# A change to a kernel

A Trainium2 kernel in Tile for eight cores. Each change is traced through the code before it is run; then its result is given, and at the end why.

## The inputs

From the reference program:

~~~python
kernel_name = 'mk_pixart_resid_d1_seqx_r4_dd5409'
~~~

The reference program's inputs, by name, type and shape, before any split over the cores:

~~~text
x: bfloat16 [8, 256, 256]
cond_1024: bfloat16 [8, 256]
ctx_1024: bfloat16 [8, 256, 256]
L0_xcond_q_mu: bfloat16 [1, 1, 256]
L0_xcond_q_logsig: bfloat16 [1, 1, 256]
L0_xcond_lnkv_g: bfloat16 [256]
L0_xcond_lnkv_b: bfloat16 [256]
L0_xcond_lnq_g: bfloat16 [256]
L0_xcond_lnq_b: bfloat16 [256]
L0_xcond_lnm_g: bfloat16 [256]
L0_xcond_lnm_b: bfloat16 [256]
L0_xcond_lnp_g: bfloat16 [256]
L0_xcond_lnp_b: bfloat16 [256]
L0_xcond_wk: bfloat16 [256, 256]
L0_xcond_bk: bfloat16 [256]
L0_xcond_wv: bfloat16 [256, 256]
L0_xcond_bv: bfloat16 [256]
L0_xcond_wq: bfloat16 [256, 256]
L0_xcond_bq: bfloat16 [256]
L0_xcond_wu: bfloat16 [256, 256]
L0_xcond_bu: bfloat16 [256]
L0_xcond_w1: bfloat16 [256, 256]
L0_xcond_b1: bfloat16 [256]
L0_xcond_w2: bfloat16 [256, 256]
L0_xcond_b2: bfloat16 [256]
L0_ffn_W_fc: bfloat16 [1024, 256]
L0_ffn_ln_w: bfloat16 [1024]
L0_ffn_ln_b: bfloat16 [1024]
L0_ffn_W_proj: bfloat16 [256, 1024]
~~~

## The kernel

This version passes the check below.

~~~python
import contextlib
import math
import concourse.bass as bass
import concourse.tile as tile
from concourse import mybir
from concourse.replica_groups import get_dma_mask_from_physical
from concourse.libnrt import PhysicalAddress, logical_to_physical_core_id
BF = mybir.dt.bfloat16
F32 = mybir.dt.float32
ALU = mybir.AluOpType
ACT = mybir.ActivationFunctionType
AX = mybir.AxisListType
ENG = mybir.EngineType
X = "L0_xcond_"
D = 256
H = 1024
LN_EPS = 1e-5
EXP_SET = "natural_log_exp_and_others"
VA = ["q_logsig", "q_mu", "lnkv_g", "lnkv_b", "bk"]
VB = ["bv", "bu", "lnp_b", "lnp_g", "lnm_g", "lnm_b", "b1", "b2", "cond"]
def _bf16_floor(v):
    m, e = math.frexp(v)
    return math.ldexp(math.floor(m * 256) / 256, e)
EPS_A = _bf16_floor(math.sqrt(D * LN_EPS))
EPS_B = math.sqrt(D * LN_EPS - EPS_A * EPS_A)
EPS_HI = _bf16_floor(LN_EPS)
EPS_LO = LN_EPS - EPS_HI
def input_shard_spec():
    b = ("core_a", "core_b", "hbm")
    return {"x": (b, None, None), "cond_1024": (b, None), "ctx_1024": (b, None, None)}
def kernel(tc, ins, outs):
    nc = tc.nc
    V, S, T, G = nc.vector, nc.scalar, nc.tensor, nc.gpsimd
    out = outs[0]
    with contextlib.ExitStack() as es:
        sb = es.enter_context(tc.sbuf_pool(name="sb", bufs=1))
        wk_ = es.enter_context(tc.sbuf_pool(name="work", bufs=2))
        ps = es.enter_context(tc.psum_pool(name="ps", bufs=1))
        recv = [sb.tile([128, 8, D], BF, name=f"recv{c}") for c in range(2)]
        def bank(tag, shape, dt=F32, name=None):
            return ps.tile(shape, dt, tag=tag, name=name or tag)
        def pc(ap):
            return ap.rearrange("(c p) d -> p c d", p=128)
        def load(q, name, ap, shape):
            t = sb.tile(shape, BF, name=name)
            q.dma_start(out=t[:], in_=ap)
            return t
        def w_in(name):
            return pc(ins[X + name][:, :])
        def vrow(q, t, i, n):
            if n == "cond":
                a = ins["cond_1024"][0:1, :]
            elif n.startswith("q_"):
                a = ins[X + n][0, 0:1, :]
            else:
                a = ins[X + n][:].unsqueeze(0)
            q.dma_start(out=t[i:i + 1, :], in_=a)
        vA = sb.tile([len(VA), D], BF, name="vA")
        vB = sb.tile([len(VB), D], BF, name="vB")
        ctx = load(nc.sync, "ctx", pc(ins["ctx_1024"][0]), [128, 2, D])
        x = load(nc.scalar, "x", pc(ins["x"][0]), [128, 2, D])
        wq = load(nc.sync, "wq", w_in("wq"), [128, 2, D])
        wk = load(nc.scalar, "wk", w_in("wk"), [128, 2, D])
        S.preload_act_table_set(EXP_SET)
        vrow(nc.gpsimd, vA, 2, "lnkv_g")
        lnqg = sb.tile([128, 2], BF, name="lnqg")
        nc.sync.dma_start(out=lnqg[:], in_=ins[X + "lnq_g"][:].rearrange("(c p) -> p c", p=128))
        vrow(nc.gpsimd, vA, 3, "lnkv_b")
        vrow(nc.gpsimd, vA, 4, "bk")
        vrow(nc.sync, vA, 0, "q_logsig")
        vrow(nc.sync, vA, 1, "q_mu")
        ident = sb.tile([128, 128], BF, name="ident")
        G.memset(ident[:], 0.0)
        G.affine_select(out=ident[:], in_=ident[:], compare_op=ALU.not_equal, fill=1.0,
                        base=0, pattern=[[-1, 128]], channel_multiplier=1)
        P = sb.tile([128, 2, D], BF, name="P")
        G.memset(P[:], -1.0 / D)
        for c in range(2):
            G.affine_select(out=P[:, c, :], in_=P[:, c, :], compare_op=ALU.not_equal, fill=1.0 - 1.0 / D,
                            base=c * 128, pattern=[[-1, D]], channel_multiplier=1)
        wv = load(nc.sync, "wv", w_in("wv"), [128, 2, D])
        wu = load(nc.sync, "wu", w_in("wu"), [128, 2, D])
        for i, n in enumerate(VB):
            vrow(nc.gpsimd, vB, i, n)
        w1 = load(nc.sync, "w1", w_in("w1"), [128, 2, D])
        w2 = load(nc.sync, "w2", w_in("w2"), [128, 2, D])
        lnv = sb.tile([16, 128], BF, name="lnv")
        nc.gpsimd.dma_start(out=lnv[0:8, :], in_=ins["L0_ffn_ln_w"][:].rearrange("(a b) -> a b", b=128))
        nc.gpsimd.dma_start(out=lnv[8:16, :], in_=ins["L0_ffn_ln_b"][:].rearrange("(a b) -> a b", b=128))
        wfc = load(nc.sync, "wfc", pc(ins["L0_ffn_W_fc"][:, :]), [128, 8, D])
        wpj = load(nc.sync, "wpj", pc(ins["L0_ffn_W_proj"][:, :]), [128, 2, H])
        def const(name, shape, val, dt=BF, eng=G):
            t = sb.tile(shape, dt, name=name)
            eng.memset(t[:], val)
            return t
        man = es.enter_context(contextlib.ExitStack())
        man.enter_context(tc.manual_schedule(engines={ENG.Activation, ENG.PE, ENG.DVE}))
        wz = const("wz", [128, 512], 0.0, BF, V)
        for r in recv:
            V.memset(r[:], 0.0)
        cc = es.enter_context(tc.collective(
            replica_groups=[list(range(8))], shared_outs=[recv[0][:], recv[1][:]], sems=2))
        warm = bank("b2", [128, 512], F32, "warm")
        for _ in range(8):
            T.matmul(warm[:], wz[:, 0:128], wz[:], start=True, stop=True)
        eps_ln = const("eps_ln", [128, 1], LN_EPS, F32, V)
        eps_d = const("eps_d", [128, 1], D * LN_EPS, F32, V)
        phalf = const("phalf", [128, 2], 0.5, F32)
        nhalf = const("nhalf", [128, 2], -0.5, F32)
        onesf = const("onesf", [128, 128], 1.0, F32)
        ones = const("ones", [128, 128], 1.0)
        ones1 = ones[0:1, :]
        eh = const("eh", [128, 1], 1.0 / H)
        ep2 = sb.tile([1, 2], BF, name="ep2")
        G.memset(ep2[:, 0:1], EPS_HI)
        G.memset(ep2[:, 1:2], EPS_LO)
        identf = sb.tile([128, 128], F32, name="identf")
        G.tensor_copy(identf[:], ident[:])
        def power(dst, src, e):
            G.tensor_tensor(out=dst, in0=src, in1=e[:, 0:dst.shape[-1]], op=ALU.pow)
        def stats2(srcs, name):
            st = sb.tile([128, 2, 6], F32, name=f"st_{name}")
            mv = sb.tile([128, 2, 2], F32, name=f"mv_{name}")
            for c in range(2):
                V.bn_stats(out=st[:, c, :], in_=srcs[c])
            for c in range(2):
                V.bn_aggr(out=mv[:, c, :], in_=st[:, c, :])
            return mv
        def rstd2(mv, name, bias, scale=1.0):
            r = sb.tile([128, 2], F32, name=f"r_{name}")
            S.activation(out=r[:], in_=mv[:, :, 1], func=ACT.Ln, bias=bias[:], scale=scale)
            S.activation(out=r[:], in_=r[:], func=ACT.Exp, scale=-0.5)
            return r
        mvc = stats2([ctx[:, 0, :], ctx[:, 1, :]], "ctx")
        rctx = rstd2(mvc, "ctx", eps_ln)
        mvx = stats2([x[:, 0, :], x[:, 1, :]], "x")
        rx = rstd2(mvx, "x", eps_ln)
        xhT_p = bank("b0", [128, 2, D], BF, "xhT_p")
        for c in range(2):
            xh = wk_.tile([128, D], BF, name="xh", tag="xh")
            V.tensor_scalar(out=xh[:], in0=ctx[:, c, :], scalar1=mvc[:, c, 0:1], scalar2=rctx[:, c:c + 1],
                            op0=ALU.subtract, op1=ALU.mult)
            for d in range(2):
                T.transpose(xhT_p[:, d, c * 128:(c + 1) * 128], xh[:, d * 128:(d + 1) * 128], ident[:])
        def transpose_w(w, tag, name):
            p = bank(tag, [128, 2, D], BF, name + "_p")
            for a in range(2):
                for b in range(2):
                    T.transpose(p[:, b, a * 128:(a + 1) * 128], w[:, a, b * 128:(b + 1) * 128], ident[:])
            t = sb.tile([128, 2, D], BF, name=name)
            V.tensor_copy(t[:], p[:])
            return t
        wqg = sb.tile([128, 2, D], BF, name="wqg")
        for c in range(2):
            V.tensor_scalar(out=wqg[:, c, :], in0=wq[:, c, :], scalar1=lnqg[:, c:c + 1], scalar2=256.0,
                            op0=ALU.mult, op1=ALU.mult)
        wqT_p = bank("b2", [128, 2, D], F32, "wqT_p")
        for k in range(2):
            for c in range(2):
                T.matmul(wqT_p[:, k, :], wqg[:, c, k * 128:(k + 1) * 128], P[:, c, :], start=c == 0, stop=c == 1)
        wqT = sb.tile([128, 2, D], BF, name="wqT")
        S.copy(out=wqT[:], in_=wqT_p[:])
        wkT = transpose_w(wk, "b1", "wkT")
        def columns(t, names, tag):
            p = bank(tag, [128, 2, 16], BF, t.name + "col_p")
            n = len(names)
            for d in range(2):
                T.transpose(p[:, d, 0:n], t[:, d * 128:(d + 1) * 128], ident[0:n, 0:n])
            cb = sb.tile([128, 2, n], BF, name=t.name + "colb")
            V.tensor_copy(cb[:], p[:, :, 0:n])
            cf = sb.tile([128, 2, n], F32, name=t.name + "colf")
            V.tensor_copy(cf[:], cb[:])
            return cb, cf
        colA, colAf = columns(vA, VA, "b4")
        colB = colBf = None
        def CB(n, d):
            t, i = (colA, VA.index(n)) if n in VA else (colB, VB.index(n))
            return t[:, d, i:i + 1]
        def C(n, d):
            t, i = (colAf, VA.index(n)) if n in VA else (colBf, VB.index(n))
            return t[:, d, i:i + 1]
        def rowb(psum, n, start, stop):
            t, names = (vA, VA) if n in VA else (vB, VB)
            i = names.index(n)
            T.matmul(psum, ident[0:len(names), i:i + 1].to_broadcast([len(names), 128]), t[:, :], start=start, stop=stop)
        rows_p = bank("b5", [128, 2, D], F32, "rows_p")
        rowb(rows_p[:, 0, :], "q_logsig", True, True)
        rowb(rows_p[:, 1, :], "q_mu", True, True)
        eB = sb.tile([128, D], BF, name="eB")
        S.activation(out=eB[:], in_=rows_p[:, 0, :], func=ACT.Exp)
        s0 = []
        for c in range(2):
            xn = wk_.tile([128, D], BF, name="xn", tag="xn")
            V.tensor_scalar(out=xn[:], in0=x[:, c, :], scalar1=mvx[:, c, 0:1], scalar2=rx[:, c:c + 1],
                            op0=ALU.subtract, op1=ALU.mult)
            V.tensor_tensor(out=xn[:], in0=xn[:], in1=eB[:], op=ALU.mult)
            s = sb.tile([128, D], BF, name=f"s0{c}")
            V.tensor_tensor(out=s[:], in0=xn[:], in1=rows_p[:, 1, :], op=ALU.add)
            s0.append(s)
        def bias_col(w, vec, tag, name):
            p = bank(tag, [128, 2], F32, name + "_p")
            for k in range(2):
                for c in range(2):
                    T.matmul(p[:, k:k + 1], w[:, c, k * 128:(k + 1) * 128], CB("lnkv_b", c), start=c == 0, stop=c == 1)
            t = sb.tile([128, 2], BF, name=name)
            for k in range(2):
                V.tensor_scalar(out=t[:, k:k + 1], in0=p[:, k:k + 1], scalar1=C(vec, k), scalar2=None, op0=ALU.add)
            return t
        bkc = bias_col(wk, "bk", "b4", "bkc")
        xhT = sb.tile([128, 2, D], BF, name="xhT")
        V.tensor_copy(xhT[:], xhT_p[:])
        M_p = bank("b3", [128, 2, D], F32, "M_p")
        for c in range(2):
            for k in range(2):
                T.matmul(M_p[:, c, :], wkT[:, k, c * 128:(c + 1) * 128], wqT[:, k, :], start=k == 0, stop=k == 1)
        M = sb.tile([128, 2, D], BF, name="M")
        S.activation(out=M[:, 0, :], in_=M_p[:, 0, :], func=ACT.Identity, scale=C("lnkv_g", 0))
        V.tensor_scalar(out=M[:, 1, :], in0=M_p[:, 1, :], scalar1=C("lnkv_g", 1), scalar2=None, op0=ALU.mult)
        bA_p = bank("b4", [128, 2], F32, "bA_p")
        for d in range(2):
            for k in range(2):
                T.matmul(bA_p[:, d:d + 1], wqT[:, k, d * 128:(d + 1) * 128], bkc[:, k:k + 1], start=k == 0, stop=k == 1)
        bA = sb.tile([128, 2], F32, name="bA")
        V.tensor_copy(bA[:], bA_p[:])
        mvs = stats2([s0[0][:], s0[1][:]], "s0")
        rs0 = rstd2(mvs, "s0", eps_d, float(D))
        s0T_p = bank("b6", [128, 2, D], BF, "s0T_p")
        s0T = sb.tile([128, 2, D], BF, name="s0T")
        for c in range(2):
            sn = wk_.tile([128, D], BF, name="sn", tag="sn")
            V.tensor_scalar(out=sn[:], in0=s0[c][:], scalar1=mvs[:, c, 0:1], scalar2=rs0[:, c:c + 1],
                            op0=ALU.subtract, op1=ALU.mult)
            for d in range(2):
                T.transpose(s0T_p[:, d, c * 128:(c + 1) * 128], sn[:, d * 128:(d + 1) * 128], ident[:])
        V.tensor_copy(s0T[:], s0T_p[:])
        A_p = bank("b0", [128, 2, D], F32, "A_p")
        for d in range(2):
            for c in range(2):
                T.matmul(A_p[:, d, :], M[:, c, d * 128:(d + 1) * 128], xhT[:, c, :], start=c == 0, stop=c == 1)
        A = sb.tile([128, 2, D], BF, name="A")
        S.activation(out=A[:, 0, :], in_=A_p[:, 0, :], func=ACT.Identity, bias=bA[:, 0:1])
        V.tensor_scalar(out=A[:, 1, :], in0=A_p[:, 1, :], scalar1=bA[:, 1:2], scalar2=None, op0=ALU.add)
        L_p = bank("b7", [128, 2, D], F32, "L_p")
        for n in range(2):
            for d in range(2):
                T.matmul(L_p[:, n, :], A[:, d, n * 128:(n + 1) * 128], s0T[:, d, :], start=d == 0, stop=d == 1)
        wvT = transpose_w(wv, "b1", "wvT")
        colB, colBf = columns(vB, VB, "b4")
        G_p = bank("b2", [128, 2, D], F32, "G_p")
        for d in range(2):
            for k in range(2):
                T.matmul(G_p[:, d, :], wu[:, k, d * 128:(d + 1) * 128], wvT[:, k, :], start=k == 0, stop=k == 1)
        Gt = sb.tile([128, 2, D], BF, name="Gt")
        S.copy(out=Gt[:], in_=G_p[:])
        bvc = bias_col(wv, "bv", "b4", "bvc")
        bvu_p = bank("b4", [128, 2], F32, "bvu_p")
        for d in range(2):
            for k in range(2):
                T.matmul(bvu_p[:, d:d + 1], wu[:, k, d * 128:(d + 1) * 128], bvc[:, k:k + 1], start=k == 0, stop=k == 1)
        bvu = sb.tile([128, 2], BF, name="bvu")
        for d in range(2):
            V.tensor_scalar(out=bvu[:, d:d + 1], in0=bvu_p[:, d:d + 1], scalar1=C("bu", d), scalar2=C("lnp_b", d),
                            op0=ALU.add, op1=ALU.add)
        Wvu_p = bank("b3", [128, 2, D], F32, "Wvu_p")
        for c in range(2):
            for d in range(2):
                T.matmul(Wvu_p[:, c, :], Gt[:, d, c * 128:(c + 1) * 128], P[:, d, :], start=d == 0, stop=d == 1)
        Wvu = sb.tile([128, 2, D], BF, name="Wvu")
        S.activation(out=Wvu[:, 0, :], in_=Wvu_p[:, 0, :], func=ACT.Identity, scale=C("lnkv_g", 0))
        V.tensor_scalar(out=Wvu[:, 1, :], in0=Wvu_p[:, 1, :], scalar1=C("lnkv_g", 1), scalar2=None, op0=ALU.mult)
        VU_p = bank("b1", [128, 2, D], F32, "VU_p")
        for n in range(2):
            for d in range(2):
                T.matmul(VU_p[:, n, :], bvu[:, d:d + 1].to_broadcast([128, 128]), P[:, d, :], start=d == 0, stop=False)
            for c in range(2):
                T.matmul(VU_p[:, n, :], xhT[:, c, n * 128:(n + 1) * 128], Wvu[:, c, :], start=False, stop=c == 1)
        VU1 = sb.tile([128, 2, D + 1], BF, name="VU1")
        G.memset(VU1[:, :, D:D + 1], 1.0)
        S.copy(out=VU1[:, 0, 0:D], in_=VU_p[:, 0, :])
        V.tensor_copy(VU1[:, 1, 0:D], VU_p[:, 1, :])
        bpcB_p = bank("b5", [128, D], F32, "bpcB_p")
        for d in range(2):
            T.matmul(bpcB_p[:], CB("lnp_b", d).to_broadcast([128, 128]), P[:, d, :], start=d == 0, stop=d == 1)
        bpcB = sb.tile([128, D], F32, name="bpcB")
        S.copy(out=bpcB[:], in_=bpcB_p[:])
        prev = []
        for c in range(2):
            pv = wk_.tile([128, D], F32, name=f"prev{c}", tag=f"prev{c}")
            V.scalar_tensor_tensor(out=pv[:], in0=s0[c][:], scalar=mvs[:, c, 0:1], in1=bpcB[:],
                                   op0=ALU.subtract, op1=ALU.subtract)
            prev.append(pv)
        W1s = sb.tile([128, 2, D], BF, name="W1s")
        for c in range(2):
            V.tensor_scalar(out=W1s[:, c, :], in0=w1[:, c, :], scalar1=C("lnm_g", c), scalar2=16.0,
                            op0=ALU.mult, op1=ALU.mult)
        b1B_p = bank("b4", [128, D], F32, "b1B_p")
        for d in range(2):
            T.matmul(b1B_p[:], CB("lnm_b", d).to_broadcast([128, 128]), w1[:, d, :], start=d == 0, stop=False)
        rowb(b1B_p[:], "b1", False, True)
        b1B = sb.tile([128, D], F32, name="b1B")
        S.copy(out=b1B[:], in_=b1B_p[:])
        Ap = sb.tile([128, 2, D], BF, name="Ap")
        Pgs = sb.tile([128, 2, D], BF, name="Pgs")
        for d in range(2):
            V.tensor_scalar(out=Ap[:, d, :], in0=A[:, d, :], scalar1=C("lnp_g", d), scalar2=None, op0=ALU.mult)
            V.tensor_scalar(out=Pgs[:, d, :], in0=P[:, d, :], scalar1=C("lnp_g", d), scalar2=16.0,
                            op0=ALU.mult, op1=ALU.mult)
        w2T = transpose_w(w2, "b5", "w2T")
        cc_p = bank("b4", [128, 2], F32, "cc_p")
        for d in range(2):
            for c in range(2):
                T.matmul(cc_p[:, d:d + 1], P[:, c, d * 128:(d + 1) * 128], CB("lnp_b", c), start=c == 0, stop=c == 1)
        bpc = sb.tile([128, 2], F32, name="bpc")
        V.tensor_copy(bpc[:], cc_p[:])
        gl = sb.tile([128, 2, 2], BF, name="gl")
        bp2 = sb.tile([128, 2], BF, name="bp2")
        for d in range(2):
            V.tensor_scalar(out=gl[:, d, 0:1], in0=C("lnp_g", d), scalar1=bpc[:, d:d + 1], scalar2=32.0 / D,
                            op0=ALU.mult, op1=ALU.mult)
            V.tensor_scalar(out=gl[:, d, 1:2], in0=C("lnp_g", d), scalar1=16.0 / D, scalar2=None, op0=ALU.mult)
            V.tensor_scalar(out=bp2[:, d:d + 1], in0=bpc[:, d:d + 1], scalar1=bpc[:, d:d + 1], scalar2=1.0 / D,
                            op0=ALU.mult, op1=ALU.mult)
        v2_p = bank("b4", [128, 2], F32, "v2_p")
        for d in range(2):
            T.matmul(v2_p[:, 0:1], ones[:], bp2[:, d:d + 1], start=d == 0, stop=d == 1)
        for d in range(2):
            T.matmul(v2_p[:, 1:2], ones[:], CB("lnp_b", d), start=d == 0, stop=d == 1)
        v2e = sb.tile([128, 1], F32, name="v2e")
        V.tensor_scalar(out=v2e[:], in0=v2_p[:, 0:1], scalar1=LN_EPS, scalar2=None, op0=ALU.add)
        mxb = sb.tile([128, 2], F32, name="mxb")
        for c in range(2):
            V.tensor_scalar(out=mxb[:, c:c + 1], in0=v2_p[:, 1:2], scalar1=1.0 / D, scalar2=mvx[:, c, 0:1],
                            op0=ALU.mult, op1=ALU.add)
        glP_p = bank("b4", [128, 2, 2], F32, "glP_p")
        for d in range(2):
            for c in range(2):
                T.matmul(glP_p[:, d, :], P[:, c, d * 128:(d + 1) * 128], gl[:, c, :], start=c == 0, stop=c == 1)
        glP = sb.tile([128, 2, 2], BF, name="glP")
        V.tensor_copy(glP[:], glP_p[:])
        PPg_p = bank("b6", [128, 2, D], F32, "PPg_p")
        for d in range(2):
            for c in range(2):
                T.matmul(PPg_p[:, d, :], P[:, c, d * 128:(d + 1) * 128], Pgs[:, c, :], start=c == 0, stop=c == 1)
        PPg = sb.tile([128, 2, D], BF, name="PPg")
        S.copy(out=PPg[:], in_=PPg_p[:])
        PAp_p = bank("b3", [128, 2, D], F32, "PAp_p")
        for d in range(2):
            for c in range(2):
                T.matmul(PAp_p[:, d, :], P[:, c, d * 128:(d + 1) * 128], Ap[:, c, :], start=c == 0, stop=c == 1)
        PAp = sb.tile([128, 2, D], BF, name="PAp")
        S.copy(out=PAp[:], in_=PAp_p[:])
        def w2_times(rhs, dst, tag, name):
            p = bank(tag, [128, 2, D], F32, name + "_p")
            for j in range(2):
                for d in range(2):
                    T.matmul(p[:, j, :], w2T[:, d, j * 128:(j + 1) * 128], rhs[:, d, :], start=d == 0, stop=d == 1)
            S.copy(out=dst, in_=p[:])
        NY = D + 4
        w2y = sb.tile([128, 2, NY], BF, name="w2y")
        G.memset(w2y[:, :, D:D + 2], 0.0)
        w2_times(P, w2y[:, :, 0:D], "b5", "w2c")
        w2l_p = bank("b4", [128, 2, 2], F32, "w2l_p")
        for j in range(2):
            for d in range(2):
                T.matmul(w2l_p[:, j, :], w2T[:, d, j * 128:(j + 1) * 128], glP[:, d, :], start=d == 0, stop=d == 1)
        V.tensor_copy(w2y[:, :, D + 2:NY], w2l_p[:])
        w2g = sb.tile([128, 2, D], BF, name="w2g")
        w2_times(PPg, w2g[:], "b6", "w2g")
        W2A = sb.tile([128, 2, D], BF, name="W2A")
        w2_times(PAp, W2A[:], "b3", "W2A")
        br_p = bank("b4", [1, NY], F32, "br_p")
        for i, n in enumerate(("b2", "cond")):
            for d in range(2):
                T.matmul(br_p[:, 0:D], CB(n, d), P[:, d, :], start=i == 0 and d == 0, stop=i == 1 and d == 1)
        for i, n in enumerate(("b2", "cond")):
            for d in range(2):
                T.matmul(br_p[:, D + 2:NY], CB(n, d), glP[:, d, :], start=i == 0 and d == 0, stop=i == 1 and d == 1)
        ybr = sb.tile([1, NY], BF, name="ybr")
        V.memset(ybr[:, D:D + 1], EPS_A)
        V.memset(ybr[:, D + 1:D + 2], EPS_B)
        V.tensor_copy(ybr[:, 0:D], br_p[:, 0:D])
        V.tensor_copy(ybr[:, D + 2:NY], br_p[:, D + 2:NY])
        gr_p = bank("b5", [1, 2, D], F32, "gr_p")
        for c in range(2):
            for i, n in enumerate(("b2", "cond")):
                for d in range(2):
                    T.matmul(gr_p[:, c, :], CB(n, d), PPg[:, d, :], start=i == 0 and d == 0, stop=i == 1 and d == 1)
        ygr = sb.tile([1, 2, D], BF, name="ygr")
        V.tensor_copy(ygr[:], gr_p[:])
        bl_p = bank("b4", [128, 2], F32, "bl_p")
        for n_ in range(2):
            for i, n in enumerate(("b2", "cond")):
                for d in range(2):
                    T.matmul(bl_p[:, n_:n_ + 1], PAp[:, d, n_ * 128:(n_ + 1) * 128], CB(n, d),
                             start=i == 0 and d == 0, stop=i == 1 and d == 1)
        bl = sb.tile([128, 2], F32, name="bl")
        V.tensor_copy(bl[:], bl_p[:])
        cB_p = bank("b6", [128, D], F32, "cB_p")
        for d in range(2):
            T.matmul(cB_p[:], CB("lnp_b", d).to_broadcast([128, 128]), A[:, d, :], start=d == 0, stop=d == 1)
        cBh = sb.tile([128, D], BF, name="cBh")
        S.mul(out=cBh[:], in_=cB_p[:], mul=1.0 / 16)
        cBl = sb.tile([128, D], BF, name="cBl")
        V.scalar_tensor_tensor(out=cBl[:], in0=cB_p[:], scalar=1.0 / 16, in1=cBh[:], op0=ALU.mult, op1=ALU.subtract)
        xbc = sb.tile([128, 2, D], F32, name="xbc")
        for c in range(2):
            V.scalar_tensor_tensor(out=xbc[:, c, :], in0=x[:, c, :], scalar=mvx[:, c, 0:1], in1=bpcB[:],
                                   op0=ALU.subtract, op1=ALU.add)
        NW = float(D * H)
        nident = sb.tile([128, 128], BF, name="nident")
        V.tensor_scalar(out=nident[:], in0=ident[:], scalar1=-1.0, scalar2=None, op0=ALU.mult)
        tn_cols = sb.tile([128, 2], BF, name="tn_cols")
        G.memset(tn_cols[:, 0:1], 2.0)
        G.memset(tn_cols[:, 1:2], -1.0)
        lncolb = sb.tile([128, 16], BF, name="lncolb")
        WfT = sb.tile([128, 2, H], BF, name="WfT")
        WpT = sb.tile([128, 8, D], BF, name="WpT")
        WpS = sb.tile([128, 8, D + 2], BF, name="WpS")
        G.memset(WpS[:, :, D:D + 1], -1.0 / H)
        G.memset(WpS[:, :, D + 1:D + 2], 1.0 / H)
        c12 = sb.tile([128, 2, D], F32, name="c12")
        xb2 = sb.tile([128, 2, D], F32, name="xb2")
        queues = {"D": [], "P": [], "A": []}
        done = set()
        def step(eng, key, deps, fn):
            queues[eng].append((key, deps, fn))
        def fill(D_=0, P_=0, A_=0):
            for q, k in (("D", D_), ("P", P_), ("A", A_)):
                while k and queues[q] and all(d in done for d in queues[q][0][1]):
                    key, _, fn = queues[q].pop(0)
                    fn()
                    done.add(key)
                    k -= 1
        def ternary_steps(w, nm):
            flat = w[:].rearrange("p a b -> p (a b)")
            ab = sb.tile([128, 4, 512], BF, name=nm + "_ab")
            pos = sb.tile([128, 4, 512], BF, name=nm + "_pos")
            neg = sb.tile([128, 4, 512], BF, name=nm + "_neg")
            th = sb.tile([128, 3], F32, name=nm + "_t")
            st = {}
            def relu(i):
                V.tensor_scalar(out=ab[:, i, :], in0=flat[:, i * 512:(i + 1) * 512], scalar1=0.0, scalar2=None, op0=ALU.max)
            def sums(i):
                if i == 0:
                    st["p"] = bank("b2", [128, 2], F32, nm + "_s")
                for k in range(4):
                    T.matmul(st["p"][:, 0:1], ab[:, i, k * 128:(k + 1) * 128], tn_cols[:, 0:1],
                             start=i == 0 and k == 0, stop=False)
                    T.matmul(st["p"][:, 0:1], flat[:, i * 512 + k * 128:i * 512 + (k + 1) * 128], tn_cols[:, 1:2],
                             start=False, stop=i == 3 and k == 3)
            def col():
                V.tensor_copy(th[:, 2:3], st["p"][:, 0:1])
            def tot():
                T.matmul(st["p"][:, 1:2], onesf[:], th[:, 2:3], start=True, stop=True)
            def thr():
                V.tensor_scalar(out=th[:, 0:1], in0=st["p"][:, 1:2], scalar1=0.5 / NW, scalar2=0.5e-6, op0=ALU.mult, op1=ALU.add)
                V.tensor_scalar(out=th[:, 1:2], in0=st["p"][:, 1:2], scalar1=-0.5 / NW, scalar2=-0.5e-6, op0=ALU.mult, op1=ALU.add)
            def cmp(i, s):
                dst, op = (pos, ALU.is_gt) if s == 0 else (neg, ALU.is_lt)
                V.tensor_scalar(out=dst[:, i, :], in0=flat[:, i * 512:(i + 1) * 512], scalar1=th[:, s:s + 1], scalar2=None, op0=op)
            for i in range(4):
                step("D", f"{nm}r{i}", [], lambda i=i: relu(i))
                step("P", f"{nm}s{i}", [f"{nm}r{i}"], lambda i=i: sums(i))
            step("D", f"{nm}col", [f"{nm}s3"], col)
            step("P", f"{nm}tot", [f"{nm}col"], tot)
            step("D", f"{nm}thr", [f"{nm}tot"], thr)
            for i in range(4):
                for s_ in range(2):
                    step("D", f"{nm}c{i}{s_}", [f"{nm}thr"], lambda i=i, s_=s_: cmp(i, s_))
            return pos[:].rearrange("p a b -> p (a b)"), neg[:].rearrange("p a b -> p (a b)")
        fpos, fneg = ternary_steps(wfc, "fc")
        ppos, pneg = ternary_steps(wpj, "pj")
        tp = {}
        def tern_T(p, sl, pos, neg):
            T.matmul(p, pos[:, sl], ident[:], start=True, stop=False)
            T.matmul(p, neg[:, sl], nident[:], start=False, stop=True)
        def wf_T(half, d):
            p = tp["f", half, d] = bank("b2", [128, 512], F32, "WfT_p")
            for i in range(4):
                hc = half * 4 + i
                tern_T(p[:, i * 128:(i + 1) * 128], slice(hc * D + d * 128, hc * D + d * 128 + 128), fpos, fneg)
        def wp_T(pr):
            p = tp["p", pr] = bank("b2", [128, 2, D], F32, "WpT_p")
            for i in range(2):
                for d in range(2):
                    hc = pr * 2 + i
                    tern_T(p[:, i, d * 128:(d + 1) * 128], slice(d * H + hc * 128, d * H + hc * 128 + 128), ppos, pneg)
        def ln_T():
            tp["ln"] = bank("b2", [128, 16], BF, "lncol_p")
            T.transpose(tp["ln"][:], lnv[:], ident[0:16, 0:16])
        def wp_S(hc):
            V.tensor_scalar(out=WpS[:, hc, 0:D], in0=WpT[:, hc, :], scalar1=lncolb[:, hc:hc + 1], scalar2=None, op0=ALU.mult)
        def c12_mm(i):
            if i == 0:
                tp["c"] = bank("b2", [128, 2, D], F32, "c12_p")
            for hc in range(8):
                lhs = ones[:] if i == 0 else lncolb[:, 8 + hc:9 + hc].to_broadcast([128, 128])
                T.matmul(tp["c"][:, i, :], lhs, WpS[:, hc, 0:D] if i == 0 else WpT[:, hc, :], start=hc == 0, stop=hc == 7)
        def c12_out():
            S.copy(out=c12[:], in_=tp["c"][:])
            for c in range(2):
                G.tensor_tensor(out=xb2[:, c, :], in0=xbc[:, c, :], in1=c12[:, 1, :], op=ALU.add)
        for half in range(2):
            for d in range(2):
                step("P", f"wfT{half}{d}", [f"fcc{half * 2 + 1}1"] + ([] if half == d == 0 else [f"wfA{(half * 2 + d - 1)}"]),
                     lambda half=half, d=d: wf_T(half, d))
                step("A", f"wfA{half * 2 + d}", [f"wfT{half}{d}"],
                     lambda half=half, d=d: S.copy(out=WfT[:, d, half * 512:(half + 1) * 512], in_=tp["f", half, d][:]))
        step("P", "lnT", ["wfA3"], ln_T)
        step("D", "lnc", ["lnT"], lambda: V.tensor_copy(lncolb[:], tp["ln"][:]))
        for pr in range(4):
            step("P", f"wpT{pr}", [f"pjc{2 + pr // 2}1"] + (["lnc"] if pr == 0 else [f"wpA{pr - 1}"]), lambda pr=pr: wp_T(pr))
            step("A", f"wpA{pr}", [f"wpT{pr}"],
                 lambda pr=pr: S.copy(out=WpT[:, pr * 2:pr * 2 + 2, :], in_=tp["p", pr][:]))
            for i in range(2):
                step("D", f"wpS{pr * 2 + i}", [f"wpA{pr}", "lnc"], lambda hc=pr * 2 + i: wp_S(hc))
        step("P", "c12a", ["wpS7"], lambda: c12_mm(0))
        step("P", "c12b", ["c12a"], lambda: c12_mm(1))
        step("A", "c12o", ["c12b"], c12_out)
        def eps_tile(name):
            t = sb.tile([128, D + 2], BF, name=name)
            G.memset(t[:, D:D + 1], EPS_A)
            G.memset(t[:, D + 1:D + 2], EPS_B)
            return t
        s1 = [eps_tile(f"s1{c}") for c in range(2)]
        x1c = [eps_tile(f"x1c{c}") for c in range(2)]
        xm, xnT = [], []
        Rb = rawS = None
        HS = [slice(0, 128), slice(128, 256)]
        for t in range(3):
            last = t == 2
            e = wk_.tile([128, 2, D], BF, name="e", tag="e")
            attn = wk_.tile([128, 2, D], BF, name="attn", tag="attn")
            sml = wk_.tile([128, 8], F32, name="sml", tag="sml")
            Ls = None if t == 0 else wk_.tile([128, 2, D], F32, name="Ls", tag="Ls")
            for n in range(2):
                nm = sml[:, n:n + 1]
                if t == 0:
                    V.tensor_reduce(out=nm, in_=L_p[:, n, :], axis=AX.X, op=ALU.max, negate=True)
                else:
                    V.tensor_tensor_reduce(out=Ls[:, n, :], in0=rawS[n][:], in1=Rb[:], scale=1.0, scalar=-3.0e38,
                                           op0=ALU.mult, op1=ALU.max, accum_out=sml[:, 6 + n:7 + n])
                    V.tensor_scalar(out=nm, in0=sml[:, 6 + n:7 + n], scalar1=-1.0, scalar2=None, op0=ALU.mult)
            fill(D_=2, P_=4)
            for n in range(2):
                src = L_p[:, n, :] if t == 0 else Ls[:, n, :]
                S.activation(out=e[:, n, :], in_=src, func=ACT.Exp, bias=sml[:, n:n + 1], accum_out=sml[:, 2 + n:3 + n])
            S.preload_act_table(ACT.Gelu)
            for n in range(2):
                V.reciprocal(out=sml[:, 4 + n:5 + n], in_=sml[:, 2 + n:3 + n])
                V.tensor_scalar(out=attn[:, n, :], in0=e[:, n, :], scalar1=sml[:, 4 + n:5 + n], scalar2=1e-8,
                                op0=ALU.mult, op1=ALU.add)
            yg = bank("b6", [128, 2, D], F32, "yg")
            T.matmul(yg[:].rearrange("p a b -> p (a b)"), ones1, ygr[:].rearrange("p a b -> p (a b)"),
                     start=True, stop=False, skip_group_check=True)
            U = [bank(f"b{c}", [128, D + 1], F32, f"U{c}") for c in range(2)]
            for n in range(2):
                for c in range(2):
                    T.matmul(U[c][:], attn[:, n, HS[c]], VU1[:, n, :], start=n == 0, stop=n == 1)
            fill(D_=2, A_=1)
            ssq = wk_.tile([128, 2], F32, name="ssq", tag="ssq")
            rc = wk_.tile([128, 4], F32, name="rc", tag="rc")
            for c in range(2):
                V.reciprocal(out=rc[:, c:c + 1], in_=U[c][:, D:D + 1])
                V.scalar_tensor_tensor(out=s1[c][:, 0:D], in0=U[c][:, 0:D], scalar=rc[:, c:c + 1], in1=prev[c][:],
                                       op0=ALU.mult, op1=ALU.add)
                junk = wk_.tile([128, D + 2], BF, name="junk", tag="junk")
                S.activation(out=junk[:], in_=s1[c][:], func=ACT.Square, accum_out=ssq[:, c:c + 1])
                power(rc[:, 2 + c:3 + c], ssq[:, c:c + 1], nhalf)
            s1T = wk_.tile([128, 2, D], BF, name="s1T", tag="s1T")
            h, y = [], []
            for c in range(2):
                p = bank(f"b{c}", [128, 2, 128], BF, f"s1T_p{c}")
                for d in range(2):
                    T.transpose(p[:, d, :], s1[c][:, HS[d]], ident[:])
                V.tensor_copy(s1T[:, :, HS[c]], p[:])
            for c in range(2):
                hh = bank(f"b{4 + c}", [128, D], F32, f"h{c}")
                for d in range(2):
                    T.matmul(hh[:], s1T[:, d, HS[c]], W1s[:, d, :], start=d == 0, stop=d == 1)
                h.append(hh)
            raw = []
            if not last:
                for n in range(2):
                    p = bank(("b7", "b3")[n], [128, D], F32, f"raw{n}")
                    for d in range(2):
                        T.matmul(p[:], Ap[:, d, HS[n]], s1T[:, d, :], start=d == 0, stop=False, skip_group_check=True)
                    raw.append(p)
            fill(A_=1)
            gT = wk_.tile([128, 2, D], BF, name="gT", tag="gT")
            hTs = []
            for c in range(2):
                hs = wk_.tile([128, D], BF, name=f"hs{c}", tag=f"hs{c}")
                V.scalar_tensor_tensor(out=hs[:], in0=h[c][:], scalar=rc[:, 2 + c:3 + c], in1=b1B[:],
                                       op0=ALU.mult, op1=ALU.add)
                hT = bank(f"b{c}", [128, 2, 128], BF, f"hT{c}")
                for j in range(2):
                    T.transpose(hT[:, j, :], hs[:, HS[j]], ident[:])
                yy = bank(f"b{4 + c}", [128, NY], F32, f"y{c}")
                T.matmul(yy[:], ones1, ybr[:], start=True, stop=False, skip_group_check=True)
                T.matmul(yy[:, 0:D], ident[:], s1[c][:, 0:D], start=False, stop=False, skip_group_check=True)
                for d in range(2):
                    T.matmul(yy[:, D + 2:NY], s1T[:, d, HS[c]], gl[:, d, :], start=False, stop=False, skip_group_check=True)
                y.append(yy)
                S.activation(out=gT[:, :, HS[c]], in_=hT[:], func=ACT.Gelu)
            fill(D_=4)
            for c in range(2):
                for d in range(2):
                    T.matmul(yg[:, c, :], s1T[:, d, HS[c]], Pgs[:, d, :], start=False, stop=False, skip_group_check=True)
            tn = wk_.tile([128, 16], F32, name="tn", tag="tn")
            q0, sv, rinv, tq, Qv, rq = (tn[:, 2 * i:2 * i + 2] for i in range(6))
            for c in range(2):
                for k in range(2):
                    T.matmul(y[c][:], gT[:, k, HS[c]], w2y[:, k, :], start=False, stop=k == 1, skip_group_check=True)
                junk = wk_.tile([128, D + 2], BF, name="junk", tag="junk")
                S.activation(out=junk[:], in_=y[c][:, 0:D + 2], func=ACT.Square, accum_out=q0[:, c:c + 1])
                if last:
                    power(rinv[:, c:c + 1], q0[:, c:c + 1], nhalf)
            for c in range(2):
                for k in range(2):
                    T.matmul(yg[:, c, :], gT[:, k, HS[c]], w2g[:, k, :], start=False, stop=k == 1, skip_group_check=True)
            if not last:
                S.preload_act_table_set(EXP_SET)
                power(sv, q0, phalf)
                st6 = wk_.tile([128, 2, 6], F32, name="st6", tag="st6")
                mv2 = wk_.tile([128, 2, 2], F32, name="mv2", tag="mv2")
                for c in range(2):
                    V.bn_stats(out=st6[:, c, :], in_=yg[:, c, :])
                for c in range(2):
                    V.bn_aggr(out=mv2[:, c, :], in_=st6[:, c, :])
                for n in range(2):
                    for k in range(2):
                        T.matmul(raw[n][:], W2A[:, k, HS[n]], gT[:, k, :], start=False, stop=False, skip_group_check=True)
                V.scalar_tensor_tensor(out=tq, in0=q0, scalar=v2e[:], in1=mv2[:, :, 1], op0=ALU.mult, op1=ALU.add)
                for c in range(2):
                    V.tensor_scalar(out=Qv[:, c:c + 1], in0=sv[:, c:c + 1], scalar1=y[c][:, D + 2:D + 3],
                                    scalar2=tq[:, c:c + 1], op0=ALU.mult, op1=ALU.add)
                power(rq, Qv, nhalf)
                power(rinv, q0, nhalf)
                dS = wk_.tile([128, D], BF, name="dS", tag="dS")
                for c in range(2):
                    V.tensor_scalar(out=dS[:, HS[c]], in0=ident[:], scalar1=sv[:, c:c + 1], scalar2=None, op0=ALU.mult)
                for n in range(2):
                    for c in range(2):
                        for i, cb in enumerate((cBh, cBl)):
                            T.matmul(raw[n][:, HS[c]], cb[:, HS[n]], dS[:, HS[c]], start=False, stop=i == 1, skip_group_check=True)
                rawS = [wk_.tile([128, D], F32, name=f"rawS{n}", tag=f"rawS{n}") for n in range(2)]
                V.tensor_scalar(out=rawS[0][:], in0=raw[0][:], scalar1=bl[:, 0:1], scalar2=None, op0=ALU.add)
                S.activation(out=rawS[1][:], in_=raw[1][:], func=ACT.Identity, bias=bl[:, 1:2])
                dR = wk_.tile([128, 2, 128], F32, name="dR", tag="dR")
                Rb = bank("b0", [128, D], F32, "Rb")
                for c in range(2):
                    V.tensor_scalar(out=dR[:, c, :], in0=identf[:], scalar1=rq[:, c:c + 1], scalar2=None, op0=ALU.mult)
                for c in range(2):
                    T.matmul(Rb[:, HS[c]], onesf[:], dR[:, c, :], start=True, stop=True)
                prev = []
                for c in range(2):
                    pv = wk_.tile([128, D], F32, name=f"prev{c}", tag=f"prev{c}")
                    S.activation(out=pv[:], in_=yg[:, c, :], func=ACT.Copy, scale=rinv[:, c:c + 1])
                    prev.append(pv)
                fill(A_=1)
            else:
                fill(D_=3, P_=2, A_=1)
                for c in range(2):
                    V.scalar_tensor_tensor(out=x1c[c][:, 0:D], in0=yg[:, c, :], scalar=rinv[:, c:c + 1], in1=xbc[:, c, :],
                                           op0=ALU.mult, op1=ALU.add)
                    junk = wk_.tile([128, D + 2], BF, name="junk", tag="junk")
                    S.activation(out=junk[:], in_=x1c[c][:], func=ACT.Square, accum_out=sv[:, c:c + 1])
                    power(rq[:, c:c + 1], sv[:, c:c + 1], nhalf)
                for c in range(2):
                    V.scalar_tensor_tensor(out=tq[:, c:c + 1], in0=y[c][:, D + 3:NY], scalar=rinv[:, c:c + 1],
                                           in1=mxb[:, c:c + 1], op0=ALU.mult, op1=ALU.add)
                    xx = sb.tile([128, D], F32, name=f"xm{c}")
                    S.activation(out=xx[:], in_=yg[:, c, :], func=ACT.Identity, scale=rinv[:, c:c + 1], bias=tq[:, c:c + 1])
                    xm.append(xx)
                fill(D_=2, P_=2, A_=2)
                for c in range(2):
                    dF = wk_.tile([128, 128], BF, name="dF", tag="dF")
                    V.tensor_scalar(out=dF[:], in0=ident[:], scalar1=rq[:, c:c + 1], scalar2=None, op0=ALU.mult)
                    p = bank(f"b{c}", [128, 2, 128], F32, f"xnT_p{c}")
                    for d in range(2):
                        T.matmul(p[:, d, :], x1c[c][:, HS[d]], dF[:], start=True, stop=True)
                    xt = sb.tile([128, 2, 128], BF, name=f"xnT{c}")
                    V.tensor_copy(xt[:], p[:])
                    xnT.append(xt)
                for _ in range(60):
                    fill(D_=1, P_=1, A_=1)
        assert not any(queues.values()), {k: [s[0] for s in v] for k, v in queues.items()}
        fin = []
        ftag = [["b2", "b3"], ["b7", "b0"]]
        g = [sb.tile([128, 8, 128], BF, name=f"fg{c}") for c in range(2)]
        gq = [sb.tile([128, 8, 128], BF, name=f"fgq{c}") for c in range(2)]
        for c in range(2):
            for half in range(2):
                p = bank(ftag[c][half], [128, 4, 128], F32, f"f{c}{half}")
                for i in range(4):
                    hc = half * 4 + i
                    for d in range(2):
                        T.matmul(p[:, i, :], WfT[:, d, hc * 128:(hc + 1) * 128], xnT[c][:, d, :], start=d == 0, stop=d == 1)
                sl = slice(half * 4, half * 4 + 4)
                S.activation(out=g[c][:, sl, :], in_=p[:], func=ACT.Gelu, scale=16.0)
                V.tensor_tensor(out=gq[c][:, sl, :], in0=g[c][:, sl, :], in1=g[c][:, sl, :], op=ALU.mult)
        for c in range(2):
            xr = wk_.tile([128, D], F32, name=f"xr{c}", tag=f"xr{c}")
            G.tensor_tensor(out=xr[:], in0=xm[c][:], in1=xb2[:, c, :], op=ALU.add)
            o = bank(f"b{4 + c}", [128, D + 3], F32, f"o{c}")
            for hc in range(8):
                T.matmul(o[:, 0:D + 2], g[c][:, hc, :], WpS[:, hc, :], start=hc == 0, stop=hc == 7, skip_group_check=True)
            for i in range(2):
                T.matmul(o[:, D + 2:D + 3], ones1, ep2[:, i:i + 1], start=False, stop=False, skip_group_check=True)
            for hc in range(8):
                T.matmul(o[:, D + 2:D + 3], gq[c][:, hc, :], eh[:], start=False, stop=hc == 7, skip_group_check=True)
            fv = wk_.tile([128, 2], F32, name=f"fv{c}", tag=f"fv{c}")
            V.tensor_scalar(out=fv[:, 0:1], in0=o[:, D:D + 1], scalar1=o[:, D + 1:D + 2], scalar2=o[:, D + 2:D + 3],
                            op0=ALU.mult, op1=ALU.add)
            power(fv[:, 1:2], fv[:, 0:1], nhalf)
            t1 = wk_.tile([128, D], F32, name=f"t1{c}", tag=f"t1{c}")
            V.scalar_tensor_tensor(out=t1[:], in0=c12[:, 0, :], scalar=o[:, D:D + 1], in1=o[:, 0:D], op0=ALU.mult, op1=ALU.add)
            rt = sb.tile([128, D], BF, name=f"res{c}")
            V.scalar_tensor_tensor(out=rt[:], in0=t1[:], scalar=fv[:, 1:2], in1=xr[:], op0=ALU.mult, op1=ALU.add)
            fin.append(rt)
            nc.sync.dma_start(out=out[0, c * 128:(c + 1) * 128, :], in_=rt[:])
        man.close()
        for arm in tc.SwitchCoreId([ENG.Pool]):
            rank = arm.logical % 8
            dst_pa = _pa_of(arm, 0)
            if rank == 0:
                cc.wait_entry_barrier(synchronizes=[recv[0][:], recv[1][:]])
                n_eng = sum(bin(m).count("1") for m in _masks(arm))
                for c in range(2):
                    cc.wait_inc(cc.sems[c], n_eng, acquire=[recv[c][:]])
            else:
                mask = get_dma_mask_from_physical(arm.pa.phys, dst_pa.phys)
                for c in range(2):
                    cc.remote_dma(recv[c][:, rank, :], fin[c][:], remote_sem=cc.sems[c],
                                  pid=dst_pa.pnc, routing_id=dst_pa.rid, dma_engine_mask=mask)
        for c in range(2):
            for q, (a, b) in zip((nc.sync, nc.scalar), ((1, 4), (4, 8))):
                q.dma_start(out=out[a:b, c * 128:(c + 1) * 128, :].rearrange("r p d -> p r d"), in_=recv[c][:, a:b, :])
def _pa_of(arm, rank):
    phys = logical_to_physical_core_id(arm.logical - arm.logical % 8 + rank, arm.pa.node_id)
    return PhysicalAddress.from_phys(phys, node_id=arm.pa.node_id)
def _masks(arm):
    return [get_dma_mask_from_physical(_pa_of(arm, r).phys, arm.pa.phys) for r in range(1, 8)]
~~~

## The check

Each version is built for the chip and then run in the instruction-level simulator with its race detector on. The run must end, and the outputs must be finite and agree with the reference within bounds. A version can fail by a data race, a semaphore race, a deadlock, NaN or inf, wrong values, a read of memory that it has not written, or a refusal by the build. The simulator fills memory that was never written with NaN and refuses most reads of bytes that still belong to an earlier tile. Tile gives a tile its slot at its first write; tiles of one tag take their slots in the order in which the code first writes them, while other ready work may be reordered; a deadlock over slots is found when the kernel is built. The race detector takes semaphore waits and drains, with what follows from them, as order. Queue order serves between TensorE's matmuls and transposes, except in the row-tile case below; on another engine it does not order a compute instruction's write after an earlier compute instruction's read, whatever the distance. It also counts as data races, when nothing orders them, two engines on one PSUM bank and 32-partition quadrant, reads included; two matmuls from different row tiles of one tiling mode into one bank and quadrant; and two Pool instructions in which different Q7 cores both read or both write the same 16 partitions, the cores being counted from each operand's start partition. A wait on an engine's compute instruction covers its earlier compute instructions. Most reads of SBUF or PSUM bytes last written under another tensor's name are refused, padding included.

## Change 1, to the kernel above

~~~diff
--- before.py
+++ after.py
@@ -93,16 +93,16 @@
             t = sb.tile(shape, dt, name=name)
             eng.memset(t[:], val)
             return t
-        man = es.enter_context(contextlib.ExitStack())
-        man.enter_context(tc.manual_schedule(engines={ENG.Activation, ENG.PE, ENG.DVE}))
         wz = const("wz", [128, 512], 0.0, BF, V)
         for r in recv:
             V.memset(r[:], 0.0)
         cc = es.enter_context(tc.collective(
             replica_groups=[list(range(8))], shared_outs=[recv[0][:], recv[1][:]], sems=2))
-        warm = bank("b2", [128, 512], F32, "warm")
-        for _ in range(8):
-            T.matmul(warm[:], wz[:, 0:128], wz[:], start=True, stop=True)
+        def keep_warm(k, tag="b2"):
+            w = bank(tag, [128, 512], F32, "warm")
+            for _ in range(k):
+                T.matmul(w[:], wz[:, 0:128], wz[:], start=True, stop=True)
+        keep_warm(8)
         eps_ln = const("eps_ln", [128, 1], LN_EPS, F32, V)
         eps_d = const("eps_d", [128, 1], D * LN_EPS, F32, V)
         phalf = const("phalf", [128, 2], 0.5, F32)
@@ -522,6 +522,8 @@
             G.memset(t[:, D:D + 1], EPS_A)
             G.memset(t[:, D + 1:D + 2], EPS_B)
             return t
+        man = es.enter_context(contextlib.ExitStack())
+        man.enter_context(tc.manual_schedule(engines={ENG.Activation, ENG.PE, ENG.DVE}))
         s1 = [eps_tile(f"s1{c}") for c in range(2)]
         x1c = [eps_tile(f"x1c{c}") for c in range(2)]
         xm, xnT = [], []
@@ -550,6 +552,7 @@
                 V.reciprocal(out=sml[:, 4 + n:5 + n], in_=sml[:, 2 + n:3 + n])
                 V.tensor_scalar(out=attn[:, n, :], in0=e[:, n, :], scalar1=sml[:, 4 + n:5 + n], scalar2=1e-8,
                                 op0=ALU.mult, op1=ALU.add)
+            keep_warm(6, "b5")
             yg = bank("b6", [128, 2, D], F32, "yg")
             T.matmul(yg[:].rearrange("p a b -> p (a b)"), ones1, ygr[:].rearrange("p a b -> p (a b)"),
                      start=True, stop=False, skip_group_check=True)
~~~

### Trace

1. The diff, hunk by hunk.
 - Hunk 1: the `manual_schedule` entry for Activation, PE and DVE leaves the top. The eight warm-up matmuls become `keep_warm(k, tag="b2")`, which makes a `[128, 512]` F32 tile (2 KiB, one bank) and reads `wz`. `keep_warm(8)` replaces the loop.
 - Hunk 2: the manual region is entered after `eps_tile` is defined, before `s1`. All set-up from `wz` to there is now ordered by Tile's scheduler.
 - Hunk 3: `keep_warm(6, "b5")` runs in each of the three trips, after `attn` and before `yg`.

2. Hunk 1, the warm tile. `T.matmul(w[:], wz[:, 0:128], wz[:], start=True, stop=True)` takes bf16 SBUF operands with K = 128, M = 128, N = 512. The output is 512 fp32, exactly one bank, TensorE's legal target. `wz` is filled over `[128, 512]` by `V.memset` under its own name. The next `b2` tile, `wqT_p`, is written by PE with `start=True` in every column before `S.copy` reads it, so nothing of the warm tile is read.

3. Hunk 2, slots. Can free ordering lock up tags that have one slot? Take `b4`: the colA tile, `bkc_p`, `bA_p`, the colB tile, `bvc_p`, `bvu_p`, `b1B_p`, `cc_p`, `v2_p`, `glP_p`, `w2l_p`, `br_p`, `bl_p`. Each has its last reader before the next one's first write in code. Likewise `b0`: `xhT_p` is copied to `xhT` before `A_p`. For `b5`: `rows_p` is read by both `s0` adds before `bpcB_p`, then `w2T_p`, `w2c_p`, `gr_p`. For `b7`: `L_p` lives into trip 0, but `raw0` is its first successor. Code order is therefore always a possible continuation, and first writes per tag keep that order.

4. Hunk 2, accumulation groups. Several banks hold two groups. In `VU_p`, n = 0 runs `bvu` d = 0 (start) and d = 1, then `Wvu` c = 0, 1; n = 1 repeats it in the other columns. If n = 1's start matmul moved ahead of n = 0's `Wvu` matmuls, it would clear n = 0's bits. By the Trainium skill's PSUM page, `first_mm` clears the whole 2 KiB bank over the written quadrants, so n = 0's later matmul would overwrite its partial sum. `v2_p` has the same exposure: column 1 needs only `lnp_b`, column 0 needs `bp2`.
 Does Tile let matmuls into one bank swap? Its bank tracker works per bank within a tensor, and two TensorE instructions there get queue order. That is an order edge without a semaphore, in traced order, so n = 0 finishes first. The Trainium skill's tensor-engine page says MATMULs start and complete in program order, so queue order suffices. No printed line shows the edge itself, which leaves a residual doubt.

5. Hunk 2, other dependencies. SBUF reads and writes such as `xn` rewritten in place, `cBl` reading `cBh`, and the two-slot tags `xh`, `sn`, `prev0` go through tile access history, with waits made for whatever order is chosen. `cc` is now opened before `man`; `man.close()` still comes before the core switch, with `cc` open. The `recv` memsets remain tracked tile writes.

6. Hunk 3, `b5`, trip 0. The previous holder is `gr_p`, read by `V.tensor_copy(ygr[:], gr_p[:])` in set-up. That reader is earlier in code and needs nothing from the loop. Six matmuls follow, then `h1` takes `b5` with `start=True` over 256 columns, then `y1` starts with a matmul over all NY = 260 columns. Only these written columns are read.

7. Trips 1 and 2. The previous holder is `y1`. Its readers in trip 0 or 1 are the Square on ACT and `scalar1=y[c][:, D + 2:D + 3]` on DVE, both emitted before the next `keep_warm`. They do not depend on the later PE work, so no cycle forms; the release wait also keeps PE off the bank while they read. After trip 2, `o1` follows `y1`, whose `y[c][:, D + 3:NY]` read is already emitted.

8. Is an open group in `b5` cut by the warm-up? `h1` and `y1` of the previous trip are closed by then. `raw` (b7, b3), `U` (b0, b1), `yg` (b6) and the fill steps (b2) are other banks, so their bits stay.

9. Weighing: the riskiest matter is two-group banks under free scheduling, closed by the queue-order edge between same-bank TensorE instructions. The riskiest new access is the warm write to `b5` after `y1`, closed by the release of `y1`. The forecast is a pass, with wrong values as the alternative.

Verdict before the run: it passes the check (chance of passing: 75 in 100).

### Result

The version passed the check.

## Why change 1 passed

A near version deadlocked:

~~~text
concourse.bass_interp.DeadlockException: Deadlock detected!
Tile warm_594 (needed by I-595, InstMatmult from kernel.py::104) is waiting for a slot of tag 'b2' of pool 'ps' (bufs=1); all of that tag's slots are held by fc_s_570.
If the tiles on a line above must be live at the same time, raise bufs= for their tag or give some of them another tag.
Core 0, ins I-596, InstMatmult from kernel.py::104 deadlocked waiting for instruction I-595, InstMatmult from kernel.py::104 to start in instruction I-596
Core 0, ins I-597, InstMatmult from kernel.py::104 deadlocked waiting for instruction I-596, InstMatmult from kernel.py::104 to start in instruction I-597
[cut]
~~~

From that version to this one:

~~~diff
--- before.py
+++ after.py
@@ -553,5 +553,5 @@
                 V.tensor_scalar(out=attn[:, n, :], in0=e[:, n, :], scalar1=sml[:, 4 + n:5 + n], scalar2=1e-8,
                                 op0=ALU.mult, op1=ALU.add)
-            keep_warm(6)
+            keep_warm(6, "b5")
             yg = bank("b6", [128, 2, D], F32, "yg")
             T.matmul(yg[:].rearrange("p a b -> p (a b)"), ones1, ygr[:].rearrange("p a b -> p (a b)"),
~~~

The easiest break is the slot of the warm-up tile inside the manual region. There ACT, PE and DVE follow code order, and every PSUM tag in `ps` has one slot (`bufs=1`).

`keep_warm(6, "b5")` holds because every user of the previous `b5` tile is already emitted. In trip 0 that tile is `gr_p`, last read by `V.tensor_copy(ygr[:], gr_p[:])`. In trips 1 and 2 it is `y1`, last read by the Square and by `scalar1=y[c][:, D + 2:D + 3]`. The slot frees without any later PE instruction.

The near version used the default tag `b2`. In trip 0, `fill(D_=2, P_=4)` emits `fcr0`, `fcr1`, then `fcs0`, `fcs1`. `sums(0)` makes `fc_s` in `b2`; `fcs2` must wait for `fcr2`, so `fcs2`, `fcs3`, `fccol`, `fctot` and `fcthr` come in later fills. `fc_s` is released only after those, yet its remaining matmuls stand behind the warm ones on PE.

That is the message's "warm_594 ... waiting for a slot of tag 'b2'", held by `fc_s_570`. The deciding rule, from the code and the message: under a fixed engine order, a one-slot tag cannot be taken while its holder still has users behind the taker. Tile found this at build, so that version has no program.

On a chip. No chip run of this version is shown, and a pass in the simulator leaves that open.

The trace in hindsight. The forecast was right. Steps 6 and 7 decided it: the last readers of `gr_p` and `y1` precede each `keep_warm(6, "b5")`. 

Step 4 rests partly on builder behaviour: it says itself that no printed line shows the edge between same-bank matmuls. The pass settles that doubt for the schedule that was simulated only; other schedules were not run. It also settles the slot questions of steps 3, 6 and 7 for this version.

Step 8 names `b2` as the fill steps' bank only for accumulation bits; it does not ask who would hold that slot.

To carry over. When a scratch PSUM tile is added inside a manually ordered region, check that every remaining user of the tile holding that one-slot tag is emitted before it, including users queued as deferred steps that a later `fill` emits.
